# A change to a kernel

A Trainium2 kernel in raw Bass. Each change is traced through the code before it is run; then its result is given, and at the end why.

## The inputs

The reference program's inputs, by name, type and shape:

~~~text
x: float32 [10000, 128]
adj: float32 [10000, 10000]
L0_gnn_item_feat: float32 [10000, 128]
L0_gnn_W_item: float32 [128, 128]
L0_gnn_b_item: float32 [128]
L0_gnn_W_user: float32 [128, 128]
L0_gnn_b_user: float32 [128]
L1_gnn_W: float32 [128, 128]
L1_gnn_a: float32 [256, 1]
~~~

## The kernel

This version passes the check below. Parts that the changes do not touch are left out, as marked.

~~~python
from contextlib import ExitStack
import concourse.bass as bass
from concourse import mybir
ALU = mybir.AluOpType
ACT = mybir.ActivationFunctionType
F32 = mybir.dt.float32
U8 = mybir.dt.uint8
U32 = mybir.dt.uint32
AX_X = mybir.AxisListType.X
P = 128
D = 128
Q = 32
A = P // Q
IB = 512
TPB = IB // P
SB = 2 * IB
SPC = 8
LN_EPS = 1e-5
SLOPE = 0.2
F_CAP = 75.0
LEAST = 1e-37
LOWEST = -3.0e38
def resnorm_two_graph_layers(nc, x, adj, item, w_item, b_item, w_user, b_user, w_att, a_att, out):
    N = x.shape[0]
    NB = N // IB
    TAIL = N - NB * IB
    TG = -(-TAIL // Q)
    TW = TG * Q
    STEPS = -(-N // P)
    WIN = STEPS * Q
    BASE = [0, WIN, 2 * WIN, N - WIN]
    DUP = 3 * WIN - BASE[3]
    NC = -(-STEPS // SPC)
    LS = STEPS - (NC - 1) * SPC
    NP = NB * IB + IB
    HC = NC // 2
    RAW = 5
    HG = IB // Q // 2
    PW = 2 * SPC * Q
    UPB = NC
    HALVES = 2 * NC
    NK = (NB + 1) // 2
    KW = IB + TW
    TZ = D + 2
    OD = D + 1
    SG = 4
    SGROUPS = -(-STEPS // SG)
    S1 = 64
    WB = IB // 4
    assert NC % 2 == 0 and NB % 2 == 1 and UPB % RAW == 0 and 0 < DUP < P and TG > HG and NK == NC
    assert TAIL == 2 * P + 16 and S1 % SG == 0 and BASE[3] + S1 * Q <= NB * IB
    def steps_of(c):
        return SPC if c < NC - 1 else LS
    with ExitStack() as ctx:
        def sb(name, shape, dt=F32):
            return ctx.enter_context(nc.sbuf_tensor(name, shape, dt))
        def sem(name):
            return ctx.enter_context(nc.semaphore(name))
        mask_dram = nc.dram_tensor("mask_scratch", [NB + 1, P, NC * WB], U32, kind="Internal").ap()
        x1_dram = nc.dram_tensor("x1_scratch", [NP, D], F32, kind="Internal").ap()
        t_dram = nc.dram_tensor("t_scratch", [1, NP], F32, kind="Internal").ap()
        s_dram = nc.dram_tensor("s_scratch", [1, NP], F32, kind="Internal").ap()
# ... lines 63 to 70 left out
        raw = area_r[:, :].rearrange("p (r g w) -> p r g w", r=RAW, g=HG)
# ... lines 72 to 85 left out
        x_in = area_s[:, 0, :].rearrange("p (t d) -> p t d", d=D)
# ... lines 87 to 92 left out
        z_right = sb("z_right", [P, TZ])
        ident = z_right[:, 0:P]
        ones = sb("ones", [P, P])
        drop_last = sb("drop_last", [P, P])
        w_in = sb("w_in", [P, 3, D])
        w_t = sb("w_t", [P, 3, D])
        a_cols = sb("a_cols", [P, 2])
        w_ts = sb("w_ts", [P, 2])
# ... lines 101 to 121 left out
        std_o = sb("std_o", [P, 2 * TPB])
        rstd_o = sb("rstd_o", [P, 2 * TPB])
        mean_r = sb("mean_r", [P, 2 * TPB])
        banks = [ctx.enter_context(nc.psum_tensor(f"bank{i}", [P, IB], F32)) for i in range(8)]
        acc1 = banks[0:2]
        ps_x, ps_z, ps_tst = banks[2], banks[3:5], banks[5]
        item_banks = (banks[4:6], banks[2:4])
        h_banks = (banks[0:2], banks[6:8])
        ps_setup = banks[6:8]
        acc2 = (banks[0:2], banks[2:4])
        ps_out = banks[4:7]
        ps_top = banks[7]
        weights_loaded = sem("weights_loaded")
        constants_made = sem("constants_made")
        weights_turned = sem("weights_turned")
        weights_turned_sb = sem("weights_turned_sb")
        wa_product = sem("wa_product")
        wa_sb = sem("wa_sb")
        setup_products = sem("setup_products")
        z_right_made = sem("z_right_made")
        item_loaded = [sem(f"item_loaded{i}") for i in range(3)]
        item_turned = sem("item_turned")
        item_turned_sb = sem("item_turned_sb")
        h_product = sem("h_product")
        h_ready = sem("h_ready")
        h_cleared = sem("h_cleared")
        adj_loaded = [sem(f"adj_loaded{i}") for i in range(RAW)]
        half_turned = sem("half_turned")
        chunk_contracted = sem("chunk_contracted")
        mask_made = sem("mask_made")
        packed_to_4 = sem("packed_to_4")
        packed_to_2 = sem("packed_to_2")
        packed_to_1 = sem("packed_to_1")
        masks_stored = [sem("masks_stored0"), sem("masks_stored1")]
        x_loaded = sem("x_loaded")
        x_turned = sem("x_turned")
        x_turned_sb = sem("x_turned_sb")
# ... lines 159 to 212 left out
        block = ctx.enter_context(nc.Block())
        def blocks(eng, body):
            body(0, 0, IB, True)
            body(1, 1, IB, False)
            body(2, 0, IB, False)
            with eng.Fori(3, NB - 1, 2) as k:
                body(k, 1, IB, False)
                body(k + 1, 0, IB, False)
            body(NB, 1, TW, False)
        def super_blocks(eng, body):
            body(0, 0, SB, True)
            body(1, 1, SB, False)
            with eng.Fori(1, NK // 2 - 1) as half:
                body(2 * half, 0, SB, False)
                body(2 * half + 1, 1, SB, False)
            body(NK - 2, 0, SB, False)
            body(NK - 1, 1, KW, False)
        def is_first(k):
            return isinstance(k, int) and k == 0
        def tiles_of(width):
            return [(t, min(P, width - t * P)) for t in range(-(-width // P))]
        def load_adjacency(eng, k, u, width, quarters):
            pair, half, slot = u // 2, u % 2, u % RAW
            cols = PW if pair < HC - 1 else (SPC + LS) * Q
            if u >= RAW:
                v = u - RAW
                eng.wait_ge(half_turned, k * HALVES + 4 * (v // 2) + v % 2 + 3)
            elif not is_first(k):
                v = u + UPB - RAW
                eng.wait_ge(half_turned, (k - 1) * HALVES + 4 * (v // 2) + v % 2 + 3)
            for a in quarters:
                lo = BASE[a] + pair * PW
                if half == 0 or width == IB:
                    src = adj[bass.ds(k * IB + half * HG * Q, HG * Q), lo:lo + cols].rearrange("(g i) w -> i g w", i=Q)
                    dst = raw[a * Q:(a + 1) * Q, slot, :, 0:cols]
                else:
                    rows = TAIL - HG * Q
                    src = adj[N - rows:N, lo:lo + cols]
                    dst = raw[a * Q:a * Q + rows, slot, 0, 0:cols]
                eng.dma_start(dst, src).then_inc(adj_loaded[slot], 16)
        def load_item(eng, c, quarters):
            if c >= 3:
                eng.wait_ge(item_turned, c - 2)
            for a in quarters:
                rows = item[BASE[a] + c * SPC * Q:BASE[a] + (c * SPC + steps_of(c)) * Q, :]
                eng.dma_start(item_in[a * Q:(a + 1) * Q, c % 3, 0:steps_of(c), :],
                              rows.rearrange("(s j) d -> j s d", j=Q)).then_inc(item_loaded[c % 3], 16)
        @block.sync
        def _(sp):
            load_item(sp, 0, (0, 1))
            for n, w in enumerate((w_item, w_user, w_att)):
                sp.dma_start(w_in[:, n, :], w).then_inc(weights_loaded, 16)
            sp.dma_start(a_cols[:, 0:1], a_att[D:2 * D, :]).then_inc(weights_loaded, 16)
            sp.dma_start(a_cols[:, 1:2], a_att[0:D, :]).then_inc(weights_loaded, 16)
            sp.dma_start(b_item_row[:, :], b_item.rearrange("(a d) -> a d", a=1).to_broadcast([P, D])).then_inc(weights_loaded, 16)
            sp.dma_start(b_user_col[:, :], b_user.rearrange("(d a) -> d a", a=1)).then_inc(weights_loaded, 16)
            def load_x(k, width):
                if not is_first(k):
                    sp.wait_ge(x_turned, k)
                if width == IB:
                    rows = x[bass.ds(k * IB, IB), :].rearrange("(t p) d -> p t d", p=P)
                    for t in (0, TPB // 2):
                        sp.dma_start(x_in[:, t:t + TPB // 2, :], rows[:, t:t + TPB // 2, :]).then_inc(x_loaded, 16)
                else:
                    full = TAIL // P
                    sp.dma_start(x_in[:, 0:full, :], x[NB * IB:NB * IB + full * P, :].rearrange("(t p) d -> p t d", p=P)).then_inc(x_loaded, 16)
                    sp.dma_start(x_in[0:TAIL - full * P, full, :], x[NB * IB + full * P:N, :]).then_inc(x_loaded, 16)
            for c in range(1, NC):
                load_item(sp, c, (0, 1))
                if c == 4:
                    load_adjacency(sp, 0, 0, IB, (0, 1))
                if c == 6:
                    load_adjacency(sp, 0, 1, IB, (0, 1))
            load_x(0, IB)
            for u in range(2, RAW):
                load_adjacency(sp, 0, u, IB, (0, 1))
            def block_loads(k, par, width, first):
                for u in range(UPB):
                    if first and u < RAW:
                        continue
                    if u == 0:
                        load_x(k, width)
                    load_adjacency(sp, k, u, width, (0, 1))
            blocks(sp, block_loads)
            def load_mask(k, par):
                for half in range(2):
                    src = mask_dram[bass.ds(2 * k + half, 1), :, :].rearrange("o p (c w) -> (o p) c w", w=WB)
                    sp.dma_start(packed_in[:, par, :, half * WB:(half + 1) * WB], src).then_inc(mask_loaded[par], 16)
            def load_x1(k):
                if not is_first(k):
                    sp.wait_ge(residual2_added, k)
                sp.dma_start(x1_in.rearrange("p (t d) -> p t d", d=D),
                             x1_dram[bass.ds(k * SB, SB), :].rearrange("(t p) d -> p t d", p=P)).then_inc(x1_loaded, 16)
            def load_t(part):
                lo, hi = (0, S1) if part == 0 else (S1, STEPS)
                for a in range(A):
                    src = t_dram[:, BASE[a] + lo * Q:BASE[a] + hi * Q].rearrange("o (s j) -> (o s) j", j=Q)
                    if part == 0:
                        src = src.rearrange("(b s) j -> s b j", s=Q)
                        dst = t_blocks[a * Q:(a + 1) * Q, 0:S1].rearrange("p (b j) -> p b j", j=Q)
                    else:
                        dst = t_blocks[a * Q:a * Q + hi - lo, S1:S1 + Q]
                    sp.dma_start(dst, src).then_inc(t_loaded[part], 16)
            def load_right(part):
                lo, hi = ((0, S1 // 2), (S1 // 2, S1), (S1, STEPS))[part]
                for a in range(A):
                    rows = x1_dram[BASE[a] + lo * Q:BASE[a] + hi * Q, :]
                    sp.dma_start(awh[a * Q:(a + 1) * Q, lo:hi, :], rows.rearrange("(s j) d -> j s d", j=Q)).then_inc(awh_loaded[part], 16)
            last = NB * HALVES
            sp.wait_ge(h_ready, NC)
            for half in range(2):
                sp.wait_ge(masks_stored[half], 16 * 4)
# ... lines 325 to 346 left out
            def layer2(k, par, width, first):
                if not (isinstance(k, int) and k >= NK - 1):
                    if not (isinstance(k, int) and k >= NK - 2):
                        sp.wait_ge(mask_unpacked, (k + 1) * NC)
                        load_mask(k + 2, par)
                    load_x1(k + 1)
            super_blocks(sp, layer2)
        @block.gpsimd
        def _(pool):
            nc.gpsimd.memset(ones[:, :], 1.0).then_inc(constants_made, 1)
            nc.gpsimd.memset(ident, 0.0).then_inc(constants_made, 1)
            pool.wait_ge(constants_made, 2)
            nc.gpsimd.affine_select(out=ident, in_=ident, compare_op=ALU.not_equal, fill=1.0, base=0,
                                    pattern=[[-1, P]], channel_multiplier=1).then_inc(constants_made, 1)
            for n in range(SPC):
                bit = 1 << (SPC - 1 - n)
                nc.gpsimd.memset(bit_of.bitcast(U8)[:, 4 * n:4 * n + 4], bit)
                last = nc.gpsimd.memset(bit_inv[:, n:STEPS:SPC], 1.0 / bit)
            last.then_inc(constants_made, 1)
            nc.gpsimd.memset(eps_col[:, :], LN_EPS)
            nc.gpsimd.memset(x1_acc[:, :], 0.0)
            nc.gpsimd.memset(t_blocks[:, :], 0.0)
            nc.gpsimd.memset(t_max[:, :], LOWEST).then_inc(constants_made, 1)
            pool.wait_ge(constants_made, 4)
            nc.gpsimd.affine_select(out=drop_last[:, :], in_=ident, compare_op=ALU.not_equal, fill=-1.0, base=1 - P,
                                    pattern=[[0, P]], channel_multiplier=1).then_inc(constants_made, 1)
            pool.wait_ge(constants_made, 6)
            nc.gpsimd.affine_select(out=drop_last[:, :], in_=drop_last[:, :], compare_op=ALU.not_equal, fill=0.0, base=2 - 2 * P,
                                    pattern=[[1, P]], channel_multiplier=1).then_inc(constants_made, 1)
            whole = DUP // Q
            pool.wait_ge(constants_made, 7)
            nc.gpsimd.memset(bit_inv[3 * Q:P, 0:whole], 0.0).then_inc(constants_made, 1)
            pool.wait_ge(constants_made, 8)
            nc.gpsimd.memset(bit_inv[3 * Q:3 * Q + DUP % Q, whole:whole + 1], 0.0).then_inc(constants_made, 1)
            pool.wait_ge(constants_made, 9)
            pool.wait_ge(h_ready, 1)
            nc.gpsimd.memset(h[3 * Q:P, 0:whole, :], 0.0).then_inc(h_cleared, 1)
            pool.wait_ge(h_cleared, 1)
            nc.gpsimd.memset(h[3 * Q:3 * Q + DUP % Q, whole:whole + 1, :], 0.0).then_inc(h_cleared, 1)
        @block.tensor
        def _(pe):
            def item_transposes(c):
                pe.wait_ge(item_loaded[c % 3], 16 * A * (c // 3 + 1))
                if c == 1:
                    pe.wait_ge(wa_sb, 1)
                if c >= 2:
                    pe.wait_ge(item_turned_sb, c - 1)
                for s in range(steps_of(c)):
                    mm = nc.tensor.transpose(item_banks[c % 2][s // 4][:, (s % 4) * P:(s % 4 + 1) * P], item_in[:, c % 3, s, :], ident)
                mm.then_inc(item_turned, 1)
            def h_products(c):
                pe.wait_ge(item_turned_sb, c + 1)
                if c >= 2:
                    pe.wait_ge(h_ready, c - 1)
                for s in range(steps_of(c)):
                    mm = nc.tensor.matmul(h_banks[c % 2][s // 4][:, (s % 4) * D:(s % 4 + 1) * D],
                                          item_t[:, c % 2, s * P:(s + 1) * P], w_t[:, 0, :], start=True, stop=True)
                mm.then_inc(h_product, 1)
            pe.wait_ge(constants_made, 3)
            item_transposes(0)
            pe.wait_ge(weights_loaded, 16 * 7)
            for n in range(3):
                mm = nc.tensor.transpose(banks[n][:, 0:D], w_in[:, n, :], ident)
            mm.then_inc(weights_turned, 1)
            pe.wait_ge(weights_turned_sb, 1)
            nc.tensor.matmul(banks[3][:, 0:2], w_t[:, 2, :], a_cols[:, :], start=True, stop=True).then_inc(wa_product, 1)
            for c in range(NC):
                if c + 1 < NC:
                    item_transposes(c + 1)
                h_products(c)
            def z_rows(k, width):
                pe.wait_ge(residual_added, k + 1)
                if is_first(k):
                    pe.wait_ge(z_right_made, 1)
                else:
                    pe.wait_ge(x1_rows_ready, k)
                for t, m in tiles_of(width):
                    mm = nc.tensor.matmul(ps_z[t // 2][0:m, (t % 2) * TZ:(t % 2 + 1) * TZ], yz[:, t * P:t * P + m], z_right[:, :],
                                          start=True, stop=True)
                mm.then_inc(z_rows_ready, 1)
            def scores_back(k):
                pe.wait_ge(scores_made, k + 1)
                if not is_first(k):
                    pe.wait_ge(scores_sb, k)
                nc.tensor.transpose(ps_tst[0:2 * TPB, 0:P], ts_col[:, :, :].rearrange("p o t -> p (o t)"), ident).then_inc(scores_turned, 1)
            def contract(k, par, width, first):
                pe.wait_ge(x_loaded, 32 * (k + 1))
                if not first:
                    pe.wait_ge(x_turned_sb, k)
                for t, m in (tiles_of(width) if width == IB else tiles_of(TAIL)):
                    mm = nc.tensor.transpose(ps_x[:, t * P:t * P + m], x_in[0:m, t, :], z_right[0:m, 0:m])
                mm.then_inc(x_turned, 1)
                for c in range(NC):
                    if first and c == 0:
                        pe.wait_ge(h_cleared, 2)
                    pe.wait_ge(half_turned, k * HALVES + 2 * c + 2)
                    if c == 0 and not (isinstance(k, int) and k < 2):
                        pe.wait_ge(relu_done, k - 1)
                    if c == 4:
                        pe.wait_ge(x_turned_sb, k + 1)
                        nc.tensor.matmul(acc1[par][:, 0:width], w_t[:, 1, :], x_t[:, 0:width], start=False, stop=False)
                    for s in range(steps_of(c)):
                        mm = nc.tensor.matmul(acc1[par][:, 0:width], h[:, c * SPC + s, :],
                                              adj_t[:, c % 2, s * width:(s + 1) * width],
                                              start=(c == 0 and s == 0), stop=(c == NC - 1 and s == LS - 1))
                    mm.then_inc(chunk_contracted, 1)
                    if not first:
                        if c == 2:
                            z_rows(k - 1, IB)
                        if c == 7:
                            scores_back(k - 1)
            pe.wait_ge(h_ready, NC)
            nc.tensor.matmul(ps_setup[0][:, 0:2], ones[:, :], w_ts[:, :], start=True, stop=True)
            pe.wait_ge(constants_made, 7)
            nc.tensor.matmul(ps_setup[1][:, 0:D], drop_last[:, :], w_in[:, 2, :], start=True, stop=True).then_inc(setup_products, 1)
            blocks(pe, contract)
            z_rows(NB, TW)
            pe.wait_ge(top_partial, 1)
            nc.tensor.transpose(ps_top[0:1, 0:P], t_part[:, :], ident).then_inc(top_turned, 1)
            pe.wait_ge(top_found, 1)
            nc.tensor.matmul(ps_top[:, P:P + 1], ones[0:1, :], t_top[0:1, 0:1], start=True, stop=True).then_inc(top_broadcast, 1)
            scores_back(NB)
            def out_products(k, width):
                pe.wait_ge(sums_sb, 2 * (k + 1))
                if not is_first(k):
                    pe.wait_ge(quotients, k)
                for t, m in tiles_of(width):
                    mm = nc.tensor.matmul(ps_out[t // 3][0:m, (t % 3) * OD:(t % 3 + 1) * OD], sums[:, t * P:t * P + m], w_fin[:, :],
                                          start=True, stop=True)
                mm.then_inc(out_product, 1)
            def layer2(k, par, width, first):
                if not (isinstance(k, int) and k < 2):
                    pe.wait_ge(sums_sb, 2 * (k - 1))
                for b in range(STEPS):
# ... lines 481 to 489 left out
                    if first and b == 40:
                        pe.wait_ge(x1_summed, NB + 1)
                        for t in range(TPB):
                            mm = nc.tensor.matmul(ps_top[:, 0:P], x1_acc[:, t * P:(t + 1) * P], ones[:, :],
                                                  start=t == 0, stop=t == TPB - 1)
                        mm.then_inc(x1_sum_product, 1)
                    if first and b == 48:
                        pe.wait_ge(x1_mean_made, 1)
                        nc.tensor.matmul(ps_top[:, 2 * P:2 * P + D], x_mean[:, :], w_in[:, 2, :], start=True, stop=True).then_inc(wh_mean_product, 1)
            super_blocks(pe, layer2)
            out_products(NK - 1, KW)
        @block.vector
        def _(dve):
            dve.wait_ge(weights_turned, 1)
            for n in range(3):
                last = nc.vector.tensor_copy(w_t[:, n, :], banks[n][:, 0:D])
            last.then_inc(weights_turned_sb, 1)
            dve.wait_ge(wa_product, 1)
            nc.vector.tensor_copy(w_ts[:, :], banks[3][:, 0:2]).then_inc(wa_sb, 1)
            def half_transposed(k, c, half, width):
                u = 2 * (c // 2) + half
                steps = steps_of(c)
                groups = HG if half == 0 or width == IB else TG - HG
                if c % 2 == 0:
                    dve.wait_ge(adj_loaded[u % RAW], (k * (UPB // RAW) + u // RAW + 1) * (16 * A))
                if half == 0 and not (is_first(k) and c < 2):
                    dve.wait_ge(chunk_contracted, k * NC + c - 1)
                    dve.wait_ge(mask_made, k * NC + c - 1)
                dst = adj_t[:, c % 2, 0:steps * width].rearrange("p (s g i) -> p s g i", s=steps, i=Q)[:, :, half * HG:half * HG + groups, :]
                src = raw[:, u % RAW, 0:groups, (c % 2) * SPC * Q:((c % 2) * SPC + steps) * Q].rearrange("p g (s i) -> p s g i", i=Q)
                nc.vector.transpose(dst, src).then_inc(half_turned, 1)
            def residual(k, width):
                dve.wait_ge(relu_done, k + 1)
                nc.vector.tensor_tensor(yz[:, 0:width], yz[:, 0:width], x_t[:, 0:width], ALU.add).then_inc(residual_added, 1)
            def z_of(t):
                return ps_z[t // 2], (t % 2) * TZ
            def row_stats1(k, width):
                dve.wait_ge(z_rows_ready, k + 1)
                tiles = tiles_of(width)
                for t, m in tiles:
                    bank, at = z_of(t)
                    last = nc.vector.bn_stats(stats[0:m, t, :], bank[0:m, at:at + D])
                last.then_inc(norm1_stats, 1)
                dve.wait_ge(norm1_stats, k + 1)
                nc.vector.nop(nofuse=True)
                for t, m in tiles:
                    last = nc.vector.bn_aggr(mv[0:m, t, :], stats[0:m, t, :])
                last.then_inc(norm1_moments, 1)
            def scores(k, width):
# ... lines 539 to 553 left out
                else:
                    nc.vector.reduce_max(t_max[:, NB:NB + 1], ts_col[:, 0, 0:2], AX_X)
                    nc.vector.tensor_copy(t_max[0:TAIL - 2 * P, NB + 1:NB + 2], ts_col[0:TAIL - 2 * P, 0, 2:3]).then_inc(t_max_taken, 1)
            def normed(k, width):
                if not is_first(k):
                    dve.wait_ge(x1_stored_dram, 16 * k)
                    dve.wait_ge(x1_summed, k)
                for t, m in tiles_of(width):
                    bank, at = z_of(t)
                    last = nc.vector.tensor_scalar(x1_rows[0:m, t, :], bank[0:m, at:at + D], mv[0:m, t, 0:1],
                                                   rstd_o[0:m, t:t + 1], ALU.subtract, ALU.mult)
                last.then_inc(x1_rows_ready, 1)
            def summed(k, width):
                dve.wait_ge(x1_rows_ready, k + 1)
                if width == IB:
                    nc.vector.tensor_tensor(x1_acc[:, :], x1_acc[:, :], x1_rows.rearrange("p t d -> p (t d)"), ALU.add).then_inc(x1_summed, 1)
                else:
                    dve.wait_ge(x1_summed, k)
                    nc.vector.tensor_tensor(x1_acc[:, 0:2 * D], x1_acc[:, 0:2 * D], x1_rows[:, 0:2, :].rearrange("p t d -> p (t d)"), ALU.add)
                    live = TAIL - 2 * P
                    nc.vector.tensor_tensor(x1_acc[0:live, 2 * D:3 * D], x1_acc[0:live, 2 * D:3 * D], x1_rows[0:live, 2, :], ALU.add).then_inc(x1_summed, 1)
            packs = packing[:, :].rearrange("p (s w) -> p s w", w=WB)
            def pack1(k, c, width):
                dve.wait_ge(mask_made, k * NC + c + 1)
                w = width // 4
                m = mask_out[:, c % 2, 0:SPC * width].bitcast(U32).rearrange("p (s w) -> p s w", s=SPC)
                nc.vector.scalar_tensor_tensor(out=packs[:, 0:4, 0:w], in0=m[:, 0:4, :], scalar=4, in1=m[:, 4:8, :],
                                               op0=ALU.logical_shift_left, op1=ALU.bitwise_or).then_inc(packed_to_4, 1)
            def pack2(k, c, width):
                dve.wait_ge(packed_to_4, k * NC + c + 1)
                w = width // 4
                nc.vector.scalar_tensor_tensor(out=packs[:, 4:6, 0:w], in0=packs[:, 0:2, 0:w], scalar=2, in1=packs[:, 2:4, 0:w],
                                               op0=ALU.logical_shift_left, op1=ALU.bitwise_or).then_inc(packed_to_2, 1)
            def pack3(k, c, width):
                dve.wait_ge(packed_to_2, k * NC + c + 1)
                if c % HC == 0 and not is_first(k):
                    dve.wait_ge(masks_stored[c // HC], 16 * k)
                w = width // 4
                at = (c % HC) * WB
                nc.vector.scalar_tensor_tensor(out=packed[:, c // HC, at:at + w], in0=packs[:, 4, 0:w], scalar=1,
                                               in1=packs[:, 5, 0:w], op0=ALU.logical_shift_left, op1=ALU.bitwise_or).then_inc(packed_to_1, 1)
            EARLY = (6, 8)
            for c in range(NC):
                if c in EARLY:
                    half_transposed(0, 0, EARLY.index(c), IB)
                n = steps_of(c)
                dve.wait_ge(h_product, c + 1)
                for q in range(-(-n // 4)):
                    m = min(4, n - 4 * q)
                    last = nc.vector.tensor_tensor(h[:, c * SPC + 4 * q:c * SPC + 4 * q + m, :],
                                                   h_banks[c % 2][q][:, 0:m * D].rearrange("p (s d) -> p s d", d=D),
                                                   b_item_row[:, None, :].to_broadcast([P, m, D]), ALU.add)
                last.then_inc(h_ready, 1)
            def transposes(k, par, width, first):
                for c in range(NC):
                    one = (k, c - 1, width) if c >= 1 else (k - 1, NC - 1, IB)
                    two = (k, c - 2, width) if c >= 2 else (k - 1, NC + c - 2, IB)
                    if not (first and c == 0):
                        half_transposed(k, c, 0, width)
                    if not first or c >= 2:
                        pack2(*two)
                    if not (first and c == 0):
                        half_transposed(k, c, 1, width)
                    if not first or c >= 2:
                        pack3(*two)
                    if not first or c >= 1:
                        pack1(*one)
                    if first and c == 1:
                        dve.wait_ge(setup_products, 1)
                        nc.vector.scalar_tensor_tensor(out=z_right[:, D:TZ], in0=ps_setup[0][:, 0:2], scalar=-1.0 / D, in1=w_ts[:, :],
                                                       op0=ALU.mult, op1=ALU.add)
                        nc.vector.tensor_copy(w_fin[:, 0:D], ps_setup[1][:, 0:D])
                        nc.vector.tensor_copy(w_fin[:, D:OD], ident[:, P - 1:P]).then_inc(z_right_made, 1)
                    if not first:
                        if c == 2:
                            residual(k - 1, IB)
                        if c == 4:
                            row_stats1(k - 1, IB)
                        if c == 5:
                            scores(k - 1, IB)
                            normed(k - 1, IB)
                        if c == 6:
                            summed(k - 1, IB)
# ... lines 637 to 655 left out
            def capped(k):
                dve.wait_ge(s_loaded[0 if is_first(k) else 1], 16)
                mine = f_row[:, 0:SB] if is_first(k) else f_row[:, bass.ds(k * SB, SB)]
                nc.vector.tensor_scalar(mine, mine, shift[:, 2:3], None, ALU.min).then_inc(s_capped, 1)
            def ab_columns(part):
                lo, hi = (0, S1) if part == 0 else (S1, STEPS)
                dve.wait_ge(columns_made, part + 1)
                nc.vector.tensor_tensor(ab_col[:, lo:hi], a_col[:, lo:hi], bit_inv[:, lo:hi], ALU.mult).then_inc(ab_made, 1)
            dve.wait_ge(shifts_made, 1)
            capped(0)
            dve.wait_ge(constants_made, 9)
            ab_columns(0)
            normed(NB, TW)
            pack3(NB, NC - 1, TW)
            summed(NB, TW)
            def unpack(k, par, width, c):
                w = width // 4
                n = steps_of(c)
                if c == 0:
                    dve.wait_ge(mask_loaded[par], (k + 1) * 16 if par == 1 else (k + 2) * 16)
                if is_first(k) and c == 0:
                    dve.wait_ge(chunk_contracted, NC * (NB + 1))
                if not (is_first(k) and c < 2):
                    dve.wait_ge(weights_made, k * STEPS + ((c - 1) * SPC if c > 0 else -LS))
                nc.vector.tensor_tensor(unpacked[:, c % 2, 0:n, 0:w], packed_in[:, par, c, None, 0:w].to_broadcast([P, n, w]),
                                        bit_of[:, 0:n, None].to_broadcast([P, n, w]), ALU.bitwise_and).then_inc(mask_unpacked, 1)
# ... lines 682 to 719 left out
            def scales2(k, width):
                nt = len(tiles_of(width))
                dve.wait_ge(norm2_deviations, k + 1)
                nc.vector.reciprocal(rstd_o[:, 0:nt], std_o[:, 0:nt]).then_inc(norm2_steps, 1)
                dve.wait_ge(norm2_steps, 2 * k + 1)
                nc.vector.scalar_tensor_tensor(out=mean_r[:, 0:nt], in0=mv[:, 0:nt, 0:1].rearrange("p t o -> p (t o)"), scalar=-1.0,
                                               in1=rstd_o[:, 0:nt], op0=ALU.mult, op1=ALU.mult).then_inc(norm2_steps, 1)
            def layer2(k, par, width, first):
# ... lines 728 to 731 left out
                for c in range(NC):
# ... lines 733 to 735 left out
                    for n in range(steps_of(c)):
                        b = c * SPC + n
                        if c > 0:
                            dve.wait_ge(step_contracted, k * STEPS + b - SPC + 1)
                        elif not first:
                            dve.wait_ge(step_contracted, k * STEPS + (n - LS + 1 if n < LS else n - LS - SPC + 1))
                        lhs = f_row[:, k * SB:k * SB + width] if isinstance(k, int) else f_row[:, bass.ds(k * SB, width)]
                        nc.vector.scalar_tensor_tensor(out=prob[:, n, 0:width], in0=lhs, scalar=c_col[:, b:b + 1],
# ... lines 744 to 764 left out
            super_blocks(dve, layer2)
            quotient(NK - 1, KW)
            row_stats2(NK - 1, KW)
            scales2(NK - 1, KW)
        @block.scalar
        def _(act):
            for c in range(NC):
                if c < 3:
                    load_item(act, c, (2, 3))
            for c in range(NC):
                act.wait_ge(item_turned, c + 1)
                if c + 3 < NC:
                    load_item(act, c + 3, (2, 3))
                if c == 2:
                    load_adjacency(act, 0, 0, IB, (2, 3))
                if c == 4:
                    load_adjacency(act, 0, 1, IB, (2, 3))
                if c >= 2:
                    act.wait_ge(h_product, c - 1)
                n = steps_of(c) * P
                for q in range(-(-n // IB)):
                    hi = min(n, (q + 1) * IB)
                    last = nc.scalar.copy(item_t[:, c % 2, q * IB:hi], item_banks[c % 2][q][:, 0:hi - q * IB])
                last.then_inc(item_turned_sb, 1)
            for u in range(2, RAW):
                load_adjacency(act, 0, u, IB, (2, 3))
            def mask_chunk(k, c, width):
                act.wait_ge(half_turned, k * HALVES + 2 * c + 2)
                if not (is_first(k) and c < 2):
                    act.wait_ge(packed_to_4, k * NC + c - 1)
                w = steps_of(c) * width
                nc.scalar.activation(mask_out[:, c % 2, 0:w], adj_t[:, c % 2, 0:w], ACT.Sign).then_inc(mask_made, 1)
            def store_masks(k, half):
                act.wait_ge(packed_to_1, k * NC + (half + 1) * HC)
                act.dma_start(mask_dram[bass.ds(k, 1), :, half * HC * WB:(half + 1) * HC * WB].rearrange("o p w -> (o p) w"),
                              packed[:, half, :]).then_inc(masks_stored[half], 16)
            def loads_ahead(k, c, nxt):
                for u in (c + RAW - 1, c + RAW):
                    if u < UPB:
                        load_adjacency(act, k, u, IB if nxt else TW, (2, 3))
                    elif nxt:
                        load_adjacency(act, k + 1, u - UPB, nxt, (2, 3))
            def relu(k, par, width):
                act.wait_ge(chunk_contracted, NC * (k + 1))
                if not is_first(k):
                    act.wait_ge(z_rows_ready, k)
                nc.scalar.activation(yz[:, 0:width], acc1[par][:, 0:width], ACT.Relu, bias=b_user_col[:, 0:1]).then_inc(relu_done, 1)
            def x_copied(k, live):
                act.wait_ge(x_turned, k + 1)
                if not is_first(k):
                    act.wait_ge(residual_added, k)
                nc.scalar.copy(x_t[:, 0:live], ps_x[:, 0:live]).then_inc(x_turned_sb, 1)
            def deviations(k, width):
                nt = len(tiles_of(width))
                act.wait_ge(norm1_moments, k + 1)
                if not is_first(k):
                    act.wait_ge(norm1_reciprocals, k)
                nc.scalar.activation(std_o[:, 0:nt], mv[:, 0:nt, 1:2].rearrange("p t o -> p (t o)"), ACT.Sqrt,
                                     bias=eps_col[:, 0:1]).then_inc(norm1_deviations, 1)
            def x1_stored(k):
                act.wait_ge(x1_rows_ready, k + 1)
                act.dma_start(x1_dram[bass.ds(k * IB, IB), :].rearrange("(t p) d -> p t d", p=P), x1_rows).then_inc(x1_stored_dram, 16)
            def scores_out(k):
                act.wait_ge(scores_turned, k + 1)
                if not is_first(k):
                    act.wait_ge(t_stored_dram, 16 * k)
                    act.wait_ge(s_stored_dram, 16 * k)
                nc.scalar.copy(ts_row[:, :], ps_tst[0:2 * TPB, 0:P]).then_inc(scores_sb, 1)
                act.wait_ge(scores_sb, k + 1)
                act.dma_start(t_dram[:, bass.ds(k * IB, IB)].rearrange("o (t p) -> (o t) p", p=P), ts_row[0:TPB, :]).then_inc(t_stored_dram, 16)
                act.dma_start(s_dram[:, bass.ds(k * IB, IB)].rearrange("o (t p) -> (o t) p", p=P), ts_row[TPB:2 * TPB, :]).then_inc(s_stored_dram, 16)
            def layer1(k, par, width, first, nxt=IB):
                live = width if width == IB else TAIL
                if first:
                    x_copied(k, live)
                for c in range(NC):
                    if c % 2 == 1:
                        loads_ahead(k, c, nxt)
                    mask_chunk(k, c, width)
                    if not first:
                        if c == 0:
                            relu(k - 1, 1 - par, IB)
                        if c == 1:
                            store_masks(k - 1, 1)
                        if c == 3:
                            x_copied(k, live)
                        if c == 4:
                            deviations(k - 1, IB)
                        if c == 6:
                            x1_stored(k - 1)
                        if c == 8:
                            scores_out(k - 1)
                    if c == HC + 1:
                        store_masks(k, 0)
# ... lines 859 to 869 left out
            nc.scalar.activation(table_warm[:, :], eps_col[:, :], ACT.Exp)
            def columns(part):
                lo, hi = (0, S1) if part == 0 else (S1, STEPS)
                act.wait_ge(t_cols_made, part + 1)
                t = t_cols[:, lo:hi]
                nc.scalar.activation(a_col[:, lo:hi], t, ACT.Exp, bias=shift[:, 0:1])
                nc.scalar.activation(c_col[:, lo:hi], t, ACT.Exp, bias=shift[:, 1:2], scale=-(1.0 - SLOPE)).then_inc(columns_made, 1)
            def f_part(k):
                act.wait_ge(s_capped, k + 1)
                mine = f_row[:, 0:SB] if is_first(k) else f_row[:, bass.ds(k * SB, SB)]
                nc.scalar.activation(mine, mine, ACT.Exp, bias=shift[:, 1:2], scale=1.0 - SLOPE).then_inc(f_ready, 1)
            def right_factors(lo, hi):
                for g in range(lo // SG, -(-hi // SG)):
                    n = min(hi, (g + 1) * SG)
                    for b in range(g * SG, n):
                        nc.scalar.activation(awh[:, b, 0:D - 1], awh[:, b, 0:D - 1], ACT.Copy, scale=ab_col[:, b:b + 1])
                    nc.scalar.copy(awh[:, g * SG:n, D - 1:D], ab_col[:, g * SG:n, None]).then_inc(right_ready, 1)
# ... lines 887 to 961 left out
_INS = ['x', 'adj', 'L0_gnn_item_feat', 'L0_gnn_W_item', 'L0_gnn_b_item', 'L0_gnn_W_user', 'L0_gnn_b_user', 'L1_gnn_W', 'L1_gnn_a']
def kernel(**inputs):
# ... lines 964 to 969 left out
    for name in _INS:
        a = _np.ascontiguousarray(inputs[name])
        arrays[f"in_{name}_dram"] = a
        args.append(nc.dram_tensor(f"in_{name}_dram", a.shape, _mybir.dt.from_np(a.dtype), kind="ExternalInput").ap())
    out = nc.dram_tensor("out_0_dram", inputs['x'].shape, _mybir.dt.float32, kind="ExternalOutput").ap()
# ... lines 975 to 978 left out
~~~

## The check

Each version is built for the chip and then run in the instruction-level simulator with its race detector on. The run must end, and the outputs must be finite and agree with the reference within bounds. A version can fail by a data race, a semaphore race, a deadlock, NaN or inf, wrong values, a read of memory that it has not written, or a refusal by the build. The simulator fills memory that was never written with NaN and refuses most reads of bytes that still belong to an earlier tile. The race detector takes semaphore waits and drains, with what follows from them, as order. Queue order serves between TensorE's matmuls and transposes, except in the row-tile case below; on another engine it does not order a compute instruction's write after an earlier compute instruction's read, whatever the distance. It also counts as data races, when nothing orders them, two engines on one PSUM bank and 32-partition quadrant, reads included; two matmuls from different row tiles of one tiling mode into one bank and quadrant; and two Pool instructions in which different Q7 cores both read or both write the same 16 partitions, the cores being counted from each operand's start partition. A wait on an engine's compute instruction covers its earlier compute instructions. Most reads of SBUF or PSUM bytes last written under another tensor's name are refused, padding included.

## Change 1, to the kernel above

~~~diff
--- before.py
+++ after.py
@@ -125,8 +125,9 @@
         banks = [ctx.enter_context(nc.psum_tensor(f"bank{i}", [P, IB], F32)) for i in range(8)]
         acc1 = banks[0:2]
         ps_x, ps_z, ps_tst = banks[2], banks[3:5], banks[5]
-        item_banks = (banks[4:6], banks[2:4])
-        h_banks = (banks[0:2], banks[6:8])
+        item_banks = (banks[4:6], (banks[1], banks[3]))
+        h_banks = banks[6:8]
+        ps_weights = banks[0]
         ps_setup = banks[6:8]
         acc2 = (banks[0:2], banks[2:4])
         ps_out = banks[4:7]
@@ -146,6 +147,7 @@
         h_ready = sem("h_ready")
         h_cleared = sem("h_cleared")
         adj_loaded = [sem(f"adj_loaded{i}") for i in range(RAW)]
+        first_loaded = [[sem(f"first_loaded{i}{u}") for u in range(2)] for i in range(2)]
         half_turned = sem("half_turned")
         chunk_contracted = sem("chunk_contracted")
         mask_made = sem("mask_made")
@@ -250,6 +252,12 @@
                     src = adj[N - rows:N, lo:lo + cols]
                     dst = raw[a * Q:a * Q + rows, slot, 0, 0:cols]
                 eng.dma_start(dst, src).then_inc(adj_loaded[slot], 16)
+        def load_first(eng, part, quarters):
+            for u in range(2):
+                for a in quarters:
+                    lo = BASE[a] + part * SPC * Q
+                    src = adj[u * HG * Q:(u + 1) * HG * Q, lo:lo + SPC * Q].rearrange("(g i) w -> i g w", i=Q)
+                    eng.dma_start(raw[a * Q:(a + 1) * Q, u, :, part * SPC * Q:(part + 1) * SPC * Q], src).then_inc(first_loaded[part][u], 16)
         def load_item(eng, c, quarters):
             if c >= 3:
                 eng.wait_ge(item_turned, c - 2)
@@ -277,21 +285,27 @@
                     full = TAIL // P
                     sp.dma_start(x_in[:, 0:full, :], x[NB * IB:NB * IB + full * P, :].rearrange("(t p) d -> p t d", p=P)).then_inc(x_loaded, 16)
                     sp.dma_start(x_in[0:TAIL - full * P, full, :], x[NB * IB + full * P:N, :]).then_inc(x_loaded, 16)
-            for c in range(1, NC):
-                load_item(sp, c, (0, 1))
-                if c == 4:
-                    load_adjacency(sp, 0, 0, IB, (0, 1))
-                if c == 6:
-                    load_adjacency(sp, 0, 1, IB, (0, 1))
+            load_item(sp, 1, (0, 1))
+            load_first(sp, 0, (0, 1))
+            load_item(sp, 2, (0, 1))
+            load_first(sp, 1, (0, 1))
+            for u in range(2, RAW):
+                load_item(sp, u + 1, (0, 1))
+                load_adjacency(sp, 0, u, IB, (0, 1))
             load_x(0, IB)
-            for u in range(2, RAW):
+            for u in range(RAW, UPB):
                 load_adjacency(sp, 0, u, IB, (0, 1))
+                if u == 6:
+                    load_item(sp, 6, (0, 1))
+                    load_item(sp, 7, (0, 1))
+                if u == 8:
+                    load_item(sp, 8, (0, 1))
+                    load_item(sp, 9, (0, 1))
             def block_loads(k, par, width, first):
+                if first:
+                    return
+                load_x(k, width)
                 for u in range(UPB):
-                    if first and u < RAW:
-                        continue
-                    if u == 0:
-                        load_x(k, width)
                     load_adjacency(sp, k, u, width, (0, 1))
             blocks(sp, block_loads)
             def load_mask(k, par):
@@ -387,8 +401,6 @@
         def _(pe):
             def item_transposes(c):
                 pe.wait_ge(item_loaded[c % 3], 16 * A * (c // 3 + 1))
-                if c == 1:
-                    pe.wait_ge(wa_sb, 1)
                 if c >= 2:
                     pe.wait_ge(item_turned_sb, c - 1)
                 for s in range(steps_of(c)):
@@ -396,24 +408,24 @@
                 mm.then_inc(item_turned, 1)
             def h_products(c):
                 pe.wait_ge(item_turned_sb, c + 1)
-                if c >= 2:
-                    pe.wait_ge(h_ready, c - 1)
+                if c >= 1:
+                    pe.wait_ge(h_ready, c)
                 for s in range(steps_of(c)):
-                    mm = nc.tensor.matmul(h_banks[c % 2][s // 4][:, (s % 4) * D:(s % 4 + 1) * D],
+                    mm = nc.tensor.matmul(h_banks[s // 4][:, (s % 4) * D:(s % 4 + 1) * D],
                                           item_t[:, c % 2, s * P:(s + 1) * P], w_t[:, 0, :], start=True, stop=True)
                 mm.then_inc(h_product, 1)
             pe.wait_ge(constants_made, 3)
             item_transposes(0)
             pe.wait_ge(weights_loaded, 16 * 7)
             for n in range(3):
-                mm = nc.tensor.transpose(banks[n][:, 0:D], w_in[:, n, :], ident)
+                mm = nc.tensor.transpose(ps_weights[:, n * D:(n + 1) * D], w_in[:, n, :], ident)
             mm.then_inc(weights_turned, 1)
             pe.wait_ge(weights_turned_sb, 1)
-            nc.tensor.matmul(banks[3][:, 0:2], w_t[:, 2, :], a_cols[:, :], start=True, stop=True).then_inc(wa_product, 1)
-            for c in range(NC):
-                if c + 1 < NC:
-                    item_transposes(c + 1)
-                h_products(c)
+            nc.tensor.matmul(ps_weights[:, 3 * D:3 * D + 2], w_t[:, 2, :], a_cols[:, :], start=True, stop=True).then_inc(wa_product, 1)
+            item_transposes(1)
+            h_products(0)
+            item_transposes(2)
+            h_products(1)
             def z_rows(k, width):
                 pe.wait_ge(residual_added, k + 1)
                 if is_first(k):
@@ -430,15 +442,23 @@
                     pe.wait_ge(scores_sb, k)
                 nc.tensor.transpose(ps_tst[0:2 * TPB, 0:P], ts_col[:, :, :].rearrange("p o t -> p (o t)"), ident).then_inc(scores_turned, 1)
             def contract(k, par, width, first):
-                pe.wait_ge(x_loaded, 32 * (k + 1))
+                def x_transposes():
+                    pe.wait_ge(x_loaded, 32 * (k + 1))
+                    if not first:
+                        pe.wait_ge(x_turned_sb, k)
+                    for t, m in (tiles_of(width) if width == IB else tiles_of(TAIL)):
+                        mm = nc.tensor.transpose(ps_x[:, t * P:t * P + m], x_in[0:m, t, :], z_right[0:m, 0:m])
+                    mm.then_inc(x_turned, 1)
                 if not first:
-                    pe.wait_ge(x_turned_sb, k)
-                for t, m in (tiles_of(width) if width == IB else tiles_of(TAIL)):
-                    mm = nc.tensor.transpose(ps_x[:, t * P:t * P + m], x_in[0:m, t, :], z_right[0:m, 0:m])
-                mm.then_inc(x_turned, 1)
+                    x_transposes()
                 for c in range(NC):
+                    if first:
+                        pe.wait_ge(h_ready, c + 1)
                     if first and c == 0:
                         pe.wait_ge(h_cleared, 2)
+                        pe.wait_ge(wa_sb, 1)
+                    if first and c == 3:
+                        x_transposes()
                     pe.wait_ge(half_turned, k * HALVES + 2 * c + 2)
                     if c == 0 and not (isinstance(k, int) and k < 2):
                         pe.wait_ge(relu_done, k - 1)
@@ -450,15 +470,20 @@
                                               adj_t[:, c % 2, s * width:(s + 1) * width],
                                               start=(c == 0 and s == 0), stop=(c == NC - 1 and s == LS - 1))
                     mm.then_inc(chunk_contracted, 1)
+                    if first:
+                        if c + 3 < NC:
+                            item_transposes(c + 3)
+                        if c + 2 < NC:
+                            h_products(c + 2)
+                        if c == NC - 1:
+                            pe.wait_ge(constants_made, 7)
+                            nc.tensor.matmul(ps_setup[0][:, 0:2], ones[:, :], w_ts[:, :], start=True, stop=True)
+                            nc.tensor.matmul(ps_setup[1][:, 0:D], drop_last[:, :], w_in[:, 2, :], start=True, stop=True).then_inc(setup_products, 1)
                     if not first:
                         if c == 2:
                             z_rows(k - 1, IB)
                         if c == 7:
                             scores_back(k - 1)
-            pe.wait_ge(h_ready, NC)
-            nc.tensor.matmul(ps_setup[0][:, 0:2], ones[:, :], w_ts[:, :], start=True, stop=True)
-            pe.wait_ge(constants_made, 7)
-            nc.tensor.matmul(ps_setup[1][:, 0:D], drop_last[:, :], w_in[:, 2, :], start=True, stop=True).then_inc(setup_products, 1)
             blocks(pe, contract)
             z_rows(NB, TW)
             pe.wait_ge(top_partial, 1)
@@ -501,17 +526,18 @@
         @block.vector
         def _(dve):
             dve.wait_ge(weights_turned, 1)
-            for n in range(3):
-                last = nc.vector.tensor_copy(w_t[:, n, :], banks[n][:, 0:D])
-            last.then_inc(weights_turned_sb, 1)
+            nc.vector.tensor_copy(w_t[:, :, :].rearrange("p n d -> p (n d)"), ps_weights[:, 0:3 * D]).then_inc(weights_turned_sb, 1)
             dve.wait_ge(wa_product, 1)
-            nc.vector.tensor_copy(w_ts[:, :], banks[3][:, 0:2]).then_inc(wa_sb, 1)
+            nc.vector.tensor_copy(w_ts[:, :], ps_weights[:, 3 * D:3 * D + 2]).then_inc(wa_sb, 1)
             def half_transposed(k, c, half, width):
                 u = 2 * (c // 2) + half
                 steps = steps_of(c)
                 groups = HG if half == 0 or width == IB else TG - HG
-                if c % 2 == 0:
-                    dve.wait_ge(adj_loaded[u % RAW], (k * (UPB // RAW) + u // RAW + 1) * (16 * A))
+                if is_first(k) and c < 2:
+                    dve.wait_ge(first_loaded[c][u], 16 * A)
+                elif c % 2 == 0:
+                    apart = 1 if u % RAW < 2 else 0
+                    dve.wait_ge(adj_loaded[u % RAW], (k * (UPB // RAW) + u // RAW + 1 - apart) * (16 * A))
                 if half == 0 and not (is_first(k) and c < 2):
                     dve.wait_ge(chunk_contracted, k * NC + c - 1)
                     dve.wait_ge(mask_made, k * NC + c - 1)
@@ -592,33 +618,32 @@
                 at = (c % HC) * WB
                 nc.vector.scalar_tensor_tensor(out=packed[:, c // HC, at:at + w], in0=packs[:, 4, 0:w], scalar=1,
                                                in1=packs[:, 5, 0:w], op0=ALU.logical_shift_left, op1=ALU.bitwise_or).then_inc(packed_to_1, 1)
-            EARLY = (6, 8)
-            for c in range(NC):
-                if c in EARLY:
-                    half_transposed(0, 0, EARLY.index(c), IB)
+            def h_added(c):
                 n = steps_of(c)
                 dve.wait_ge(h_product, c + 1)
                 for q in range(-(-n // 4)):
                     m = min(4, n - 4 * q)
                     last = nc.vector.tensor_tensor(h[:, c * SPC + 4 * q:c * SPC + 4 * q + m, :],
-                                                   h_banks[c % 2][q][:, 0:m * D].rearrange("p (s d) -> p s d", d=D),
+                                                   h_banks[q][:, 0:m * D].rearrange("p (s d) -> p s d", d=D),
                                                    b_item_row[:, None, :].to_broadcast([P, m, D]), ALU.add)
                 last.then_inc(h_ready, 1)
             def transposes(k, par, width, first):
                 for c in range(NC):
                     one = (k, c - 1, width) if c >= 1 else (k - 1, NC - 1, IB)
                     two = (k, c - 2, width) if c >= 2 else (k - 1, NC + c - 2, IB)
-                    if not (first and c == 0):
-                        half_transposed(k, c, 0, width)
+                    if first and c < 2:
+                        h_added(c)
+                    half_transposed(k, c, 0, width)
                     if not first or c >= 2:
                         pack2(*two)
-                    if not (first and c == 0):
-                        half_transposed(k, c, 1, width)
+                    half_transposed(k, c, 1, width)
                     if not first or c >= 2:
                         pack3(*two)
                     if not first or c >= 1:
                         pack1(*one)
-                    if first and c == 1:
+                    if first and c >= 2:
+                        h_added(c)
+                    if isinstance(k, int) and k == 1 and c == 1:
                         dve.wait_ge(setup_products, 1)
                         nc.vector.scalar_tensor_tensor(out=z_right[:, D:TZ], in0=ps_setup[0][:, 0:2], scalar=-1.0 / D, in1=w_ts[:, :],
                                                        op0=ALU.mult, op1=ALU.add)
@@ -768,17 +793,8 @@
             scales2(NK - 1, KW)
         @block.scalar
         def _(act):
-            for c in range(NC):
-                if c < 3:
-                    load_item(act, c, (2, 3))
-            for c in range(NC):
+            def item_copied(c):
                 act.wait_ge(item_turned, c + 1)
-                if c + 3 < NC:
-                    load_item(act, c + 3, (2, 3))
-                if c == 2:
-                    load_adjacency(act, 0, 0, IB, (2, 3))
-                if c == 4:
-                    load_adjacency(act, 0, 1, IB, (2, 3))
                 if c >= 2:
                     act.wait_ge(h_product, c - 1)
                 n = steps_of(c) * P
@@ -786,8 +802,15 @@
                     hi = min(n, (q + 1) * IB)
                     last = nc.scalar.copy(item_t[:, c % 2, q * IB:hi], item_banks[c % 2][q][:, 0:hi - q * IB])
                 last.then_inc(item_turned_sb, 1)
-            for u in range(2, RAW):
-                load_adjacency(act, 0, u, IB, (2, 3))
+            load_item(act, 0, (2, 3))
+            load_item(act, 1, (2, 3))
+            load_first(act, 0, (2, 3))
+            load_item(act, 2, (2, 3))
+            load_first(act, 1, (2, 3))
+            for c in range(3):
+                item_copied(c)
+                load_item(act, c + 3, (2, 3))
+                load_adjacency(act, 0, c + 2, IB, (2, 3))
             def mask_chunk(k, c, width):
                 act.wait_ge(half_turned, k * HALVES + 2 * c + 2)
                 if not (is_first(k) and c < 2):
@@ -835,12 +858,17 @@
                 act.dma_start(s_dram[:, bass.ds(k * IB, IB)].rearrange("o (t p) -> (o t) p", p=P), ts_row[TPB:2 * TPB, :]).then_inc(s_stored_dram, 16)
             def layer1(k, par, width, first, nxt=IB):
                 live = width if width == IB else TAIL
-                if first:
-                    x_copied(k, live)
                 for c in range(NC):
                     if c % 2 == 1:
                         loads_ahead(k, c, nxt)
                     mask_chunk(k, c, width)
+                    if first:
+                        if c == 3:
+                            x_copied(k, live)
+                        if c + 3 < NC:
+                            item_copied(c + 3)
+                        if c + 6 < NC:
+                            load_item(act, c + 6, (2, 3))
                     if not first:
                         if c == 0:
                             relu(k - 1, 1 - par, IB)
~~~

### Trace

1. The hunks in order.
 - Banks: odd item chunks move to banks 1 and 3. `h_banks` shrinks to banks 6 and 7, and `ps_weights` is bank 0.
 - `first_loaded`: four new semaphores, with `load_first` filling slots 0 and 1 of `raw` in column halves.
 - SP queue: reordered, and block 0 units 5 to 9 move into the preamble.
 - PE: `wa_sb` wait moved; `h_products` single-buffered; item work and setup products moved into block 0's `contract`, and its x transposes moved from the head of `contract` to c = 3.
 - DVE: one weight copy, new `adj_loaded` counts, `h_added` inside `transposes`, `z_right` written at k = 1.
 - ACT: `item_copied` and loads spread through block 0; `x_copied(0)` at c = 3.

2. Sizes. `NK == NC`, `UPB % RAW == 0` and TAIL 272 fit NC = 10, NB = 19, N = 10000. That gives STEPS 79, LS 7, HALVES 20, DUP 112 and HG 8, and every assert holds with these.

3. Are the first adjacency pieces complete? Each `first_loaded[part][u]` gets two DMAs from SP and two from ACT, so 64 in all. The wait is `16 * A` = 64, the full total. Parts 0 and 1 cover columns 0:256 and 256:512; c = 0 reads the first and c = 1 the second.

4. Do the later counts match? Slots 0 and 1 receive no `adj_loaded` increment for u = 0, 1. For k = 0, u = 5 the wait is (0+1+1-1)*64 = 64, the first increment total on slot 0. For k = 1, u = 0 it is 2*64. Slots 2 to 4 keep `apart` = 0. A middle block k is shifted by the same one load, and the tail still issues four DMAs per unit. Unit 5 overwrites slot 0 after `half_turned` 3, which follows DVE's waits on both parts of that slot; unit 6 needs 4. Counts close.

5. Is bank 0 safe? Three transposes fill columns 0:384. DVE copies them, PE waits `weights_turned_sb`, then writes 384:386; DVE waits `wa_product`. Block 0's accumulator starts there only after `pe.wait_ge(wa_sb, 1)` in `contract`. `item_transposes(1)` no longer needs that wait, since it writes banks 1 and 3. The rearranged `w_t` is contiguous and 384 fp32 fit in one bank.

6. Are the item banks safe? T(c) waits `item_turned_sb` c-1, meaning chunk c-2 is copied out of the same pair. `item_t` slots wait `h_product` c-1. `item_in` reload waits `item_turned` c-2. Bank 1 becomes `acc1[1]` in block 1; by then `h_products(9)` has waited `item_turned_sb` 10. Banks 3, 4 and 5 are covered by that same wait. `ps_x` is bank 2, which no item chunk uses now, so x transposes at c = 3 meet no other user.

7. Single-buffered h. `h_products(c)` waits `h_ready` c, so DVE has read the previous chunk from banks 6 and 7. The setup products at c = 9 write those banks after `pe.wait_ge(h_ready, c + 1)` = 10. Bits cleared by `start=True` in other banks do not touch bank 0's open accumulation: the Trainium skill's PSUM page limits the clear to the bank written.

8. Deadlock at the start? PE runs T0, weights, T1, h0, T2, h1; h1 needs `h_ready` 1. DVE's c = 0 does `h_added(0)` first, needing only `h_product` 1. ACT copies 0 and 1, then copy 2 needs `item_turned` 3 and `h_product` 1, both available. Pool clears h after `h_ready` 1, letting contract 0 start.

9. Deadlock in the first trips? After contract 0, PE does T3 (needs copy 1) and h2 (needs copy 2 and `h_ready` 2). DVE's c = 1 places `h_added(1)` ahead of its transposes, and `h_product` 2 is already there. ACT after `mask_chunk(0,0)` waits for T3, and DVE's `pack1(0,0)` needs `mask_made` 1. All move.

10. A middle trip, c = 5. After contract 5, T8 needs copy 6 and h7 needs copy 7 and `h_ready` 7. Copy 7 is in ACT's trip 4 and needs T7 from PE's trip 4 tail, plus `h_product` 6. `h_ready` 7 is DVE's `h_added(6)`, after transposes needing `chunk_contracted` 5 and `pack1(5)` needing `mask_made` 6. ACT's `mask_chunk(0,5)` needs `half_turned` 12 and `packed_to_4` 4, already reached; `h_product` 7 came in trip 4. No cycle. The last trips, c = 8 and 9, drop T and h, and contract 9 needs only `h_added(9)`.

11. SP order. Unit 6 needs `half_turned` 4; items 6 and 7 need `item_turned` 4 and 5, from the tails of contracts 0 and 1. Unit 8 needs 8; items 8 and 9 need 6 and 7, from contracts 2 and 3. Contract 3 tail's T6 needs item 6, queued earlier. Unit 9 needs `half_turned` 11, after contract 3. T8, in contract 5's tail, follows item 8. Does any load sit behind something that needs it? Contract 3 needs `x_loaded` 32, issued before unit 5; contract 4 needs `x_turned_sb` 1, from ACT trip 3, whose units 7 and 8 need only `half_turned` 7 and 8. No cycle appears.

12. Removed setup order. `z_right` columns D:TZ are written at k = 1, c = 1 after `setup_products`, and the first `z_rows(0)` waits `z_right_made`. x and item transposes read only the identity columns. PE's constants wait 7 still precedes setup, so DVE's later `summed(0)` use of `x1_acc` and ACT's `eps_col` stay ordered. `w_ts` is read by PE after `wa_sb`.

13. Pool. The h memsets touch steps 0 to 3 of partitions 96 up, all in chunk 0; DVE's later h writes are other steps, and contract 0 waits `h_cleared` 2.

14. Sharing of storage. Definitions of `item_in`, `item_t`, `x_t`, `mask_out` and `adj_t` are among the left-out lines 63 to 121. Item work now overlaps the second `adj_t` slot, `mask_out`, `packing` and `x_t`, where the earlier code finished it before some of them. Whether any shares bytes cannot be read off. Layer code partly left out (kernel, layer2, quotient, row_stats2, scores) is not judged.

15. Weighing: the printed lines show no race, cycle or unwritten read. The riskiest new access is the item chunk traffic inside block 0, closed by `pe.wait_ge(h_ready, c)` in `h_products` and `item_turned_sb` c-1 in `item_transposes`. The remaining doubt is hidden storage sharing, which could appear as a data race. The forecast is a pass.

Verdict before the run: it passes the check (chance of passing: 70 in 100).

### Result

The version passed the check. It also gave the right result on a Trainium2 chip.

## Why change 1 passed

A near version failed with a semaphore race:

~~~text
SemaphoreRace: DVE (I-3465) waits for semaphore $116 adj_loaded0 >= 64, which can be met by Activation (I-6324) (incremented it to 16), Activation (I-6325) (incremented it to 32), Activation (I-6330) (incremented it to 48), SP (I-63) (incremented it to 64) and also by Activation (I-6331) (incremented it to 80), SP (I-64) (incremented it to 96), SP (I-69) (incremented it to 112), SP (I-70) (incremented it to 128): on hardware the wait may pass after either.
~~~

From that version to this one:

~~~diff
--- before.py
+++ after.py
@@ -148,4 +148,5 @@
         h_cleared = sem("h_cleared")
         adj_loaded = [sem(f"adj_loaded{i}") for i in range(RAW)]
+        first_loaded = [[sem(f"first_loaded{i}{u}") for u in range(2)] for i in range(2)]
         half_turned = sem("half_turned")
         chunk_contracted = sem("chunk_contracted")
@@ -257,5 +258,5 @@
                     lo = BASE[a] + part * SPC * Q
                     src = adj[u * HG * Q:(u + 1) * HG * Q, lo:lo + SPC * Q].rearrange("(g i) w -> i g w", i=Q)
-                    eng.dma_start(raw[a * Q:(a + 1) * Q, u, :, part * SPC * Q:(part + 1) * SPC * Q], src).then_inc(adj_loaded[u], 16)
+                    eng.dma_start(raw[a * Q:(a + 1) * Q, u, :, part * SPC * Q:(part + 1) * SPC * Q], src).then_inc(first_loaded[part][u], 16)
         def load_item(eng, c, quarters):
             if c >= 3:
@@ -534,8 +535,8 @@
                 groups = HG if half == 0 or width == IB else TG - HG
                 if is_first(k) and c < 2:
-                    dve.wait_ge(adj_loaded[u], (c + 1) * (16 * A))
+                    dve.wait_ge(first_loaded[c][u], 16 * A)
                 elif c % 2 == 0:
-                    parts = 1 if u % RAW < 2 else 0
-                    dve.wait_ge(adj_loaded[u % RAW], (k * (UPB // RAW) + u // RAW + 1 + parts) * (16 * A))
+                    apart = 1 if u % RAW < 2 else 0
+                    dve.wait_ge(adj_loaded[u % RAW], (k * (UPB // RAW) + u // RAW + 1 - apart) * (16 * A))
                 if half == 0 and not (is_first(k) and c < 2):
                     dve.wait_ge(chunk_contracted, k * NC + c - 1)
~~~

The easiest place to break was the split first load. `load_first` fills slots 0 and 1 of `raw`, each in two column halves, and DVE reads half 0 while half 1 may still be landing. Each `first_loaded[part][u]` receives two DMAs from SP and two from Activation, so `dve.wait_ge(first_loaded[c][u], 16 * A)` waits for 64, the full total of one half.

The near version counted both halves on `adj_loaded[u]`: eight DMAs, 128 in all, with a wait at 64 for half 0. Its message lists eight increments of `adj_loaded0` and shows 64 reached by three Activation DMAs and one SP DMA. By issue order I-6330 is likely a half-1 load, while I-64, likely a half-0 load, came after 64.

The deciding rule is in the Trainium skill's DMA page: completion is not FIFO, and DMAs in flight that share a semaphore can fill each other's count. The message applies it.

Later loads stay countable: unit 5 waits `half_turned` 3, after DVE has consumed both first waits on slot 0, and `apart` gives (0+1+1-1)*64 = 64. The kernel before the change loaded each whole unit under one count of 64, gating slot reuse by `half_turned`. No chip run of the near version is shown; this one gave the right result there.

The trace in hindsight. Step 3 decided it: two SP and two Activation DMAs per `first_loaded` semaphore make 64, "the full total". Step 4 carried the shifted counts through: 64 for unit 5 and 128 for block 1's unit 0, both correct on recount. The trace's riskiest access, the item chunks, is closed by the waits it quotes.



Step 14 rested on left-out definitions of `item_in`, `item_t`, `x_t`, `mask_out` and `adj_t`. The pass settles its doubt for the checker: no hidden sharing produced a race there. Step 2 took N = 10000, the first dimension of `x` in the inputs, and it fits the asserts.

To carry over. When a load is split so that one part is consumed while the next is in flight, check that each wait is the full total of a semaphore that only that part increments, or that every increment it does not count is ordered after the wait or after the increments it counts, and that later waits on the old semaphore drop the moved increments.
